# A change to a kernel

A Trainium2 kernel in raw Bass. Each change is traced through the code before it is run; then its result is given, and at the end why.

## The inputs

The reference program's inputs, by name, type and shape:

~~~text
x: float32 [16, 56, 256]
ctx_2048: float32 [16, 1500, 256]
L0_attn_w_qkv: float32 [768, 256]
L0_attn_w_out: float32 [256, 256]
L0_attn_w_c1: float32 [64, 256]
L0_attn_w_c2: float32 [1, 64]
L0_xattn_wq: float32 [256, 256]
L0_xattn_bq: float32 [256]
L0_xattn_wkv: float32 [512, 256]
L0_xattn_bkv: float32 [512]
L0_xattn_wp: float32 [256, 256]
L0_xattn_bp: float32 [256]
L0_ffn_gate_w: float32 [256, 8]
L0_ffn_gate_b: float32 [8]
L0_ffn_w1: float32 [8, 256, 1024]
L0_ffn_b1: float32 [8, 1024]
L0_ffn_w2: float32 [8, 1024, 256]
L0_ffn_b2: float32 [8, 256]
~~~

## The kernel

This version passes the check below. Parts that the changes do not touch are left out, as marked.

~~~python
from contextlib import ExitStack
import numpy as np
import concourse.bass as bass
from concourse import mybir
ALU = mybir.AluOpType
ACT = mybir.ActivationFunctionType
AX = mybir.AxisListType
F32 = mybir.dt.float32
F32R = mybir.dt.float32r
BF16 = mybir.dt.bfloat16
F16 = mybir.dt.float16
U32 = mybir.dt.uint32
I32 = mybir.dt.int32
B, S, D = 16, 56, 256
M = 1500
H, DH = 16, 16
E, F = 8, 1024
P = 128
CH = D // P
SP = 64
TILES = B * SP // P
HG = P // DH
PD = 2 * DH
KS = 3 * PD
KA = KS + 2
PAIRS = H // 2
QW = 2 * S
VW = DH + 1
CHUNKS, MC = 3, 500
MT = 125
TPC = MC // MT
UNITS = 4 * CHUNKS
FT = F // P
EARLY_W1, EARLY_W2 = 6, 3
A_STEPS = 15
GT = 2 * B * S // P + E - 1
DUMP = GT * P
EPS = 1e-5
ROUND = 12582912.0
SHIFT = 4096.0
MASKED = -1e30
BANK_S = 0
BANK_T = 3
BANK_O = 5
BANK_KV = 6
XG_BANK, Y_BANK = 0, 1
H_BANK, TH_BANK = 2, 4
BANK_A = 7
def decoder_layer(nc, x_tok, x_T, ctx_T, w_qkv_T, w_out_T, wq, bq_row, w_kv_T, bk_col, bv_row, wp, bp_row,
                  gate_w, gate_b_row, w1, b1, w2, b2, rope_cos, rope_sin, head_mask, pair_mask, causal, ident, iota_row, sel,
                  before, valid, dump, iota_tiles, out):
    with ExitStack() as ctx:
        def sb(name, shape, dt=F32):
            return ctx.enter_context(nc.sbuf_tensor(name, shape, dt))[:]
        def sem(name):
            return ctx.enter_context(nc.semaphore(name))
        ps = ctx.enter_context(nc.psum_tensor("ps", [P, 8, 512], F32))
# ... lines 58 to 87 left out
        def sb(name, shape, dt=F32):
            return attention.enter_context(nc.sbuf_tensor(name, shape, dt))[:]
# ... lines 90 to 104 left out
        v_sb = sb("v_sb", [P, 2, M // MT, H, VW])
# ... lines 106 to 203 left out
        unit_done = sem("unit_done")
        k_hi_done = sem("k_hi_done")
        unit_out = sem("unit_out")
        s_done = sem("s_done")
        max_done = sem("max_done")
# ... lines 209 to 213 left out
        exp_done = sem("exp_done")
# ... lines 215 to 247 left out
        a_y_done = sem("a_y_done")
        a_ln = sem("a_ln")
        a_rstd_done = sem("a_rstd_done")
        a_x1_done = sem("a_x1_done")
        a_x1_kept = sem("a_x1_kept")
        a_quant = sem("a_quant")
        a_xq_done = sem("a_xq_done")
        a_txq_done = sem("a_txq_done")
        a_xqT_done = sem("a_xqT_done")
        a_qp_done = sem("a_qp_done")
        a_q1_done = sem("a_q1_done")
        a_q_done = sem("a_q_done")
        a_tq_done = sem("a_tq_done")
        a_qhi_done = sem("a_qhi_done")
        a_qlo_done = sem("a_qlo_done")
        b_grid = sem("b_grid")
        b_oq_done = sem("b_oq_done")
        b_toq_done = sem("b_toq_done")
        b_oqT_done = sem("b_oqT_done")
        b_p_done = sem("b_p_done")
        b_sum = sem("b_sum")
        b_ln = sem("b_ln")
        b_rstd_done = sem("b_rstd_done")
        b_x2_done = sem("b_x2_done")
        b_x2_kept = sem("b_x2_kept")
        b_tx2_done = sem("b_tx2_done")
        b_x2T_done = sem("b_x2T_done")
        b_gate_done = sem("b_gate_done")
        b_lg_done = sem("b_lg_done")
        p_dve = sem("p_dve")
        p_pe = sem("p_pe")
        p_act = sem("p_act")
        w_in = [sem(f"w_in{e}") for e in range(E)]
        w_late = [sem(f"w_late{e}") for e in range(E)]
        w_ready = sem("w_ready")
        zeroed = sem("zeroed")
        scattered = sem("scattered")
        xg_in = sem("xg_in")
        b1_in = sem("b1_in")
        b2_in = sem("b2_in")
        y_out = sem("y_out")
        tx_done = sem("tx_done")
        xgT_done = sem("xgT_done")
        m1_done = sem("m1_done")
        hb_done = sem("hb_done")
        gelu_done = sem("gelu_done")
        th_done = sem("th_done")
        hT_act = sem("hT_act")
        hT_dve = sem("hT_dve")
        m2_done = sem("m2_done")
        y_ready = sem("y_ready")
        gathered = [sem(f"gathered{t}") for t in range(TILES)]
        f_sum = sem("f_sum")
        f_stat = sem("f_stat")
        f_var = sem("f_var")
        f_rstd = sem("f_rstd")
        f_out = sem("f_out")
        k_dram = nc.dram_tensor("k_dram", (CH, P, 2, MC), F16).ap()
        xs = nc.dram_tensor("xs", (DUMP + 2 * TILES * P, D), F32).ap()
        ys = nc.dram_tensor("ys", (GT * P, D), F32).ap()
        xs_tiles = xs[0:DUMP].rearrange("(g p) n -> g p n", p=P)
        ys_tiles = ys.rearrange("(g p) n -> g p n", p=P)
        FOR_KV = [(wkv_raw, w_kv_T), (bk_sb[:], bk_col), (bv_b[:], bv_row)]
        FOR_DEC = [(wqkv_sb[:], w_qkv_T), (cos_sb[:], rope_cos), (sin_sb[:], rope_sin), (id32[:], ident),
                   (hmask[:], head_mask), (pmask[:], pair_mask), (causal_sb[:], causal), (wout_sb[:], w_out_T)]
        SMALL = [(w_nat[0], wq), (w_nat[1], wp), (bq_b[:], bq_row), (bp_b[:], bp_row), (gw_sb[:], gate_w),
                 (gb_b[:], gate_b_row), (sel_sb[:], sel), (before32, before), (valid_sb[:], valid),
                 (dump_sb[:], dump), (iota_t[:], iota_tiles), (iota8[:], iota_row)]
        def unit_slots(slot):
            edges = [0, 2, 3, 5, 6, 8, 9, 11, UNITS]
            us = list(range(edges[slot - 1], edges[slot]))
            return us[:1], us[1:]
        B_SLOTS = {3: 0, 5: 1, 6: 2, 9: 3, 10: 4, 11: 5}
        A_AT = {s: s - 1 if s < 6 else s - 2 for s in range(1, 2 + A_STEPS) if s != 6}
        A_AT_ACT = {s: k for s, k in A_AT.items() if k not in (4, 9)} | {6: 4, 12: 9}
        block = ctx.enter_context(nc.Block())
        at = {}
        @block.vector
        def _(dve):
            V = nc.vector
            def quantise(src, am, s, rs, t1, dst, own, n, rows):
                shape = [P, rows, D]
                V.tensor_reduce(am, src, AX.X, ALU.max, apply_absolute_value=True).then_inc(own, 1)
                dve.wait_ge(own, n + 1)
                V.tensor_scalar(s, am, 1.0 / 127.0, 1e-8, ALU.mult, ALU.max).then_inc(own, 1)
                dve.wait_ge(own, n + 2)
                V.reciprocal(rs, s).then_inc(own, 1)
                dve.wait_ge(own, n + 3)
                V.tensor_tensor(t1, src, rs.unsqueeze(2).to_broadcast(shape), ALU.mult).then_inc(own, 1)
                dve.wait_ge(own, n + 4)
                V.tensor_scalar(t1, t1, ROUND, ROUND - 127.0, ALU.add, ALU.max).then_inc(own, 1)
                dve.wait_ge(own, n + 5)
                V.tensor_scalar(dst, t1, ROUND + 127.0, ROUND, ALU.min, ALU.subtract).then_inc(own, 1)
            dve.wait_ge(kv_in, 16 * len(FOR_KV))
            V.tensor_copy(wkv_hi[:], wkv_raw).then_inc(set_dve, 1)
            dve.wait_ge(set_dve, 1)
            V.tensor_tensor(wkv_lo[:], wkv_raw, wkv_hi[:].bitcast(F32), ALU.subtract).then_inc(set_dve, 1)
            def weights_to_int8(n):
                quantise(w_nat[n], w_am[:, :, n], w_s[:, :, n], w_rs[:, :, n], w_t[n], w_int[n], set_dve, 2 + 8 * n, CH)
                for c in range(CH):
                    V.tensor_scalar(w_diag[n][:, c], id32[:], w_s[:, c, n:n + 1], None, ALU.mult).then_inc(set_dve, 1)
            def ctx_hi_step(b, j, c, first=False):
                k = (CHUNKS * j + c) % 2
                dve.wait_ge(ctx_in[k], 8 * (CHUNKS * b + c - k) + 16)
                if not first:
                    dve.wait_ge(unit_done, 4 * (CHUNKS * b + c - 1))
                V.tensor_copy(ctx_hi[:, k], ctx_raw[:, k]).then_inc(ctx_hi_done, 1)
            def unit_step(b, par, u):
                c, g = u // 4, u % 4
                if g < 2:
                    dve.wait_ge(unit_done, UNITS * b + u + 1)
                    dve.wait_ge(k_hi_done, 2 * (CHUNKS * b + c) + g + 1)
                    V.scalar_tensor_tensor(k_two[:, g, 1], ps[:, BANK_KV, 0:MC], bk_sb[:, g:g + 1], k_two[:, g, 0],
                                           ALU.add, ALU.subtract).then_inc(unit_out, 1)
            def max_step(b, p):
                n = PAIRS * b + p + 1
                dve.wait_ge(s_done, n)
                V.tensor_reduce(negmax[0:QW], ps[0:QW, BANK_S:BANK_S + CHUNKS, 0:MC], AX.XY, ALU.max,
                                negate=True).then_inc(max_done, 1)
                dve.wait_ge(max_done, n)
                V.tensor_scalar(nm_row[0:QW, KS:KS + 1], negmax[0:QW], 1.0 / SHIFT, None, ALU.mult).then_inc(nm_hi_done, 1)
                dve.wait_ge(nm_hi_done, n)
                V.scalar_tensor_tensor(nm_row[0:QW, KS + 1:KA], negmax[0:QW], 1.0 / SHIFT, nm_row[0:QW, KS:KS + 1],
                                       ALU.mult, ALU.subtract).then_inc(nm_lo_done, 1)
            def o_step(b, par, t):
                rows = slice(SP * par, SP * par + S)
                dve.wait_ge(o_back_done, b + 1)
                o = ps[rows, BANK_O, 0:H * VW].rearrange("p (h d) -> p h d", d=VW)
                V.reciprocal(rsum[rows].unsqueeze(2), o[:, :, DH:VW]).then_inc(rsum_done, 1)
                dve.wait_ge(rsum_done, b + 1)
                dst = o_all[rows, bass.ds(t, 1)].rearrange("p a (h d) -> p (a h) d", h=H)
                V.tensor_tensor(dst, o[:, :, 0:DH], rsum[rows].unsqueeze(2).to_broadcast([S, H, DH]), ALU.mult).then_inc(o_read, 1)
                dve.wait_ge(o_read, b + 1)
                flat = o_all[rows, bass.ds(t, 1)].rearrange("p a n -> p (a n)")
                V.tensor_tensor(flat, flat, bv_b[rows], ALU.add).then_inc(o_done, 1)
            def a_step(k, t):
                if k == 0:
                    dve.wait_ge(a_qk_done, t + 1)
                    qk = ps[:, BANK_A].rearrange("p (h d) -> p h d", d=DH)
                    V.tensor_tensor(a_t1.rearrange("p (h d) -> p h d", d=DH), qk,
                                    cos_sb[:].unsqueeze(1).to_broadcast([P, 2 * H, DH]), ALU.mult).then_inc(a_rope_mul, 1)
                    qk2 = ps[:, BANK_A].rearrange("p (h i e) -> p h i e", i=DH // 2, e=2)
                    t2 = a_t2.rearrange("p (h i e) -> p h i e", i=DH // 2, e=2)
                    for e in range(2):
                        V.tensor_tensor(t2[:, :, :, e], qk2[:, :, :, 1 - e],
                                        sin_sb[:, e].unsqueeze(1).to_broadcast([P, 2 * H, DH // 2]), ALU.mult).then_inc(a_rope_mul, 1)
                    dve.wait_ge(a_rope_mul, 3 * t + 3)
                    V.tensor_tensor(a_t1, a_t1, a_t2, ALU.add).then_inc(a_rope, 1)
                elif k in (3, 4):
                    g = k - 3
                    dve.wait_ge(a_s_done, 2 * t + g + 1)
                    V.tensor_tensor(a_s[:, HG * g:HG * g + HG], ps[:, BANK_A].rearrange("p (h s) -> p h s", h=HG),
                                    causal_sb[:].unsqueeze(1).to_broadcast([P, HG, SP]), ALU.add).then_inc(a_masked, 1)
                    if g == 1:
                        dve.wait_ge(a_masked, 2 * t + 2)
                        V.tensor_reduce(a_mx[:], a_s, AX.X, ALU.max).then_inc(a_max_done, 1)
                        dve.wait_ge(a_max_done, t + 1)
                        V.tensor_tensor(a_s, a_s, a_mx[:].unsqueeze(2).to_broadcast([P, H, SP]), ALU.subtract).then_inc(a_sub_done, 1)
                elif k == 5:
                    dve.wait_ge(a_exp_done, t + 1)
                    V.tensor_reduce(a_sum[:], a_p.rearrange("p (h s) -> p h s", h=H), AX.X, ALU.add).then_inc(a_sum_done, 1)
                    dve.wait_ge(a_sum_done, t + 1)
                    V.reciprocal(a_rs[:], a_sum[:]).then_inc(a_rs_done, 1)
                elif k == 7:
                    dve.wait_ge(a_rs_done, t + 1)
                    dve.wait_ge(a_pv_done, t + 1)
                    for j in range(2):
                        rows = slice(SP * j, SP * j + SP)
                        src = ps[rows, BANK_A].rearrange("p (r j x) -> p r j x", r=PAIRS, j=2)[:, :, j]
                        V.tensor_tensor(a_o[rows].rearrange("p (r h d) -> p r h d", r=PAIRS, h=2),
                                        src.rearrange("p r (h d) -> p r h d", h=2),
                                        a_rs[rows].rearrange("p (r h) -> p r h", h=2).unsqueeze(3).to_broadcast([SP, PAIRS, 2, DH]),
                                        ALU.mult).then_inc(a_o_done, 1)
                elif k == 9:
                    dve.wait_ge(a_out_done, t + 1)
                    V.tensor_tensor(a_y, ps[:, BANK_A, 0:D], a_x[:], ALU.add).then_inc(a_y_done, 1)
                    dve.wait_ge(a_y_done, t + 1)
# ... lines 425 to 460 left out
            def kbd_part(j):
                dve.wait_ge(a_qkT_done, 1)
                for g in range(CH):
                    V.tensor_tensor(a_kbd[:, j, g], a_qkT[:, CH + g, SP * j:SP * j + SP].unsqueeze(1).to_broadcast([P, HG, SP]),
                                    hmask[:].unsqueeze(2).to_broadcast([P, HG, SP]), ALU.mult).then_inc(a_kbd_done, 1)
            def b_step(k, t):
                if k == 2:
                    dve.wait_ge(b_p_done, t + 1)
                    V.scalar_tensor_tensor(b_y, ps[:, BANK_A, 0:D], b_s[:], swp_b[:], ALU.mult, ALU.mult).then_inc(b_sum, 1)
                elif k == 5:
                    dve.wait_ge(b_gate_done, t + 1)
                    V.tensor_tensor(lg_all[:, bass.ds(t, 1)].rearrange("p a e -> p (a e)"), ps[:, BANK_A, 0:E], gb_b[:],
                                    ALU.add).then_inc(b_lg_done, 1)
                    dve.wait_ge(b_x2_kept, t + 1)
# ... lines 475 to 504 left out
            def unit_steps(b, j, us, ctx_on):
                for u in us:
                    unit_step(b, j, u)
                    if u % 4 == 3:
                        c = u // 4
                        if c == 0:
                            ctx_hi_step(b, j, 2)
                        elif ctx_on:
                            ctx_hi_step(b + 1, 1 - j, c - 1)
# ... lines 514 to 539 left out
            for k in range(A_STEPS):
                if k < UNITS:
                    unit_steps(0, 0, [k], True)
                a_step(k, 0)
# ... lines 544 to 570 left out
            def own(ins):
                ins.then_inc(p_dve, 1)
                n[0] += 1
            def settle():
                dve.wait_ge(p_dve, n[0])
# ... lines 576 to 636 left out
            for i, dst in enumerate((sel1, sel2)):
                own(V.tensor_tensor(dst, dst, slots, ALU.mult))
            settle()
            slot_f = sm8[:, 9].rearrange("p t e -> p (t e)")[:, 0:2 * TILES].rearrange("p (t k) -> p t k", k=2)
            for i, src in enumerate((sel1, sel2)):
                own(V.tensor_reduce(slot_f[:, :, i], src, AX.X, ALU.add))
            settle()
            own(V.tensor_tensor(slot_scatter[:], slot_f, dump_sb[:], ALU.add))
            at["slots"] = n[0]
            own(V.tensor_copy(slot_gather[:], slot_f))
            def bias_step(g, first=False):
                for i in range(2):
                    dve.wait_ge(m1_done, 2 * g + i + 1)
                    if i == 0:
                        dve.wait_ge(b1_in, 16 * (g + 1))
                        if not first:
                            dve.wait_ge(gelu_done, g)
                    V.tensor_tensor(hb[:, 512 * i:512 * i + 512], ps[:, H_BANK + i], b1_row[:, 512 * i:512 * i + 512],
                                    ALU.add).then_inc(hb_done, 1)
            def around(g, left=GT, first=False):
                dve.wait_ge(th_done, 2 * g + 2)
                V.tensor_copy(hT[:, 4:8], ps[:, TH_BANK + 1].rearrange("p (f n) -> p f n", f=4)).then_inc(hT_dve, 1)
                if left > 1:
                    bias_step(g + 1)
                dve.wait_ge(m2_done, g + 1)
                dve.wait_ge(b2_in, 16 * (g + 1))
                if not first:
                    dve.wait_ge(y_out, 16 * g)
                V.tensor_tensor(y_sb[:], ps[:, Y_BANK, 0:D], b2_row[:], ALU.add).then_inc(y_ready, 1)
            bias_step(0, True)
            around(0, first=True)
            with dve.Fori(1, GT - 3) as g:
                around(g)
            for left in (3, 2, 1):
                around(GT - left, left)
            def normalise(t):
                dve.wait_ge(f_rstd, t + 1)
                V.tensor_scalar(o_all[:, t], acc[:, t], mv8[:, t, 0:1], sm[:, 5, t:t + 1],
                                ALU.subtract, ALU.mult).then_inc(f_out, 1)
            for t in range(TILES):
                dve.wait_ge(gathered[t], 32)
                for k in range(2):
                    V.scalar_tensor_tensor(acc[:, t], got[:, k, t], comb[:, k, t:t + 1], acc[:, t], ALU.mult, ALU.add).then_inc(f_sum, 1)
                    dve.wait_ge(f_sum, 2 * t + k + 1)
                V.bn_stats(st8[:, t], acc[:, t]).then_inc(f_stat, 1)
                dve.wait_ge(f_stat, 2 * t + 1)
                V.bn_aggr(mv8[:, t], st8[:, t]).then_inc(f_stat, 1)
                dve.wait_ge(f_stat, 2 * t + 2)
                V.tensor_scalar(sm[:, 4, t:t + 1], mv8[:, t, 1:2], EPS, None, ALU.add).then_inc(f_var, 1)
                if t >= 3:
                    normalise(t - 3)
            for t in range(TILES - 3, TILES):
                normalise(t)
        @block.sync
        def _(sp):
            for dst, src in FOR_KV:
                sp.dma_start(dst, src[:]).then_inc(kv_in, 16)
            def load_x(t, first=False):
                if not first:
                    sp.wait_ge(a_y_done, t)
                sp.dma_start(a_x[:], x_tok[bass.ds(t, 1)].rearrange("a p n -> (a p) n")).then_inc(x_in, 16)
                sp.dma_start(a_xT[:], x_T[bass.ds(t, 1)].rearrange("a p c n -> (a p) c n")).then_inc(x_in, 16)
            def load_ctx(b, j, c, first=False):
                if not first:
                    sp.wait_ge(ctx_lo_done, CHUNKS * b + c - 1)
                sp.dma_start(ctx_raw[:, (CHUNKS * j + c) % 2], ctx_T[bass.ds(b, 1), c].rearrange("a p c n -> (a p) c n")).then_inc(ctx_in[(CHUNKS * j + c) % 2], 16)
            def k_chunk(b, par, c, ctx_next):
                for g in range(CH):
                    sp.wait_ge(unit_out, UNITS * b + 4 * c + g + 1)
                    sp.dma_start(k_dram[g], k_two[:, g]).then_inc(k_out[g], 16)
                    sp.wait_ge(k_out[g], 16 * (CHUNKS * b + c + 1))
                    for i, part in enumerate((0, 1, 0)):
                        sp.dma_start(k_st[PD * i:PD * i + PD, par, 4 * g:4 * g + 4, MC * c:MC * c + MC],
                                     k_dram[g, :, part].rearrange("(r d) n -> d r n", r=4)).then_inc(k_in[g], 16)
                    if g == 0 and ctx_next is not None:
                        load_ctx(ctx_next[0], ctx_next[1], c)
            load_ctx(0, 0, 0, True)
            load_x(0, True)
            for dst, src in FOR_DEC:
                sp.dma_start(dst, src[:]).then_inc(dec_in, 16)
            load_ctx(0, 0, 1, True)
            for dst, src in SMALL:
                sp.dma_start(dst, src[:]).then_inc(small_in, 16)
            load_ctx(0, 0, 2)
            sp.wait_ge(set_pool, 11)
            sp.dma_start(k_st[KS:KA].rearrange("p a r n -> p (a r) n")[:, 1:, 0:M],
                         k_st[KS:KA, 0, 0:1, 0:M].to_broadcast([KA - KS, 2 * PAIRS - 1, M])).then_inc(ones_in, 16)
            k_chunk(0, 0, 0, (1, 1))
            sp.wait_ge(set_pool, 5)
            sp.dma_start(xs_tiles.rearrange("g p n -> p g n"), zeros[:].unsqueeze(1).to_broadcast([P, GT, D])).then_inc(zeroed, 16)
            k_chunk(0, 0, 1, (1, 1))
            k_chunk(0, 0, 2, (1, 1))
            with sp.Fori(0, TILES - 1) as it:
                load_x(it + 1)
                for j in range(2):
                    for c in range(CHUNKS):
                        k_chunk(2 * it + 1 + j, 1 - j, c, (2 * it + 2 + j, j))
            for c in range(CHUNKS):
                k_chunk(B - 1, 1, c, None)
            sp.wait_ge(o_done, B)
            for e in range(EARLY_W1):
                sp.dma_start(w1_sb[:, e], w1[e]).then_inc(w_in[e], 16)
            sp.wait_ge(b_lg_done, TILES)
            sp.wait_ge(b_x2_kept, TILES)
            for e in range(EARLY_W2):
                sp.dma_start(w2_sb[:, e], w2[e]).then_inc(w_in[e], 16)
            def load_xg(g):
                sp.dma_start(xg[:], xs_tiles[bass.ds(g, 1)].rearrange("a p n -> (a p) n")).then_inc(xg_in, 16)
            def load_b1(g):
                e = sp.value_load(e_tab[0:1, bass.ds(g, 1)], min_val=0, max_val=E - 1)
                sp.dma_start(b1_row[:], b1[bass.ds(e, 1)].to_broadcast([P, F])).then_inc(b1_in, 16)
            def load_b2(g):
                e = sp.value_load(e_tab[0:1, bass.ds(g, 1)], min_val=0, max_val=E - 1)
                sp.dma_start(b2_row[:], b2[bass.ds(e, 1)].to_broadcast([P, D])).then_inc(b2_in, 16)
            sp.wait_ge(p_dve, at["tiles known"])
            load_b1(0)
            load_b2(0)
            sp.wait_ge(scattered, 16 * 2 * TILES)
            load_xg(0)
            sp.wait_ge(tx_done, 1)
            load_xg(1)
            sp.wait_ge(hb_done, 2)
            load_b1(1)
            sp.wait_ge(tx_done, 2)
            load_xg(2)
            def around(g, left=GT):
                if left > 2:
                    sp.wait_ge(hb_done, 2 * g + 4)
                    load_b1(g + 2)
                if left > 3:
                    sp.wait_ge(tx_done, g + 3)
                    load_xg(g + 3)
                sp.wait_ge(y_ready, g + 1)
                sp.dma_start(ys_tiles[bass.ds(g, 1)].rearrange("a p n -> (a p) n"), y_sb[:]).then_inc(y_out, 16)
                if left > 1:
                    load_b2(g + 1)
            with sp.Fori(0, GT - 3) as g:
# ... lines 774 to 797 left out
            def ctx_lo_step(b, j, c, first=False):
                if not first:
                    pool.wait_ge(unit_done, 4 * (CHUNKS * b + c - 1))
                k = (CHUNKS * j + c) % 2
                pool.wait_ge(ctx_hi_done, CHUNKS * b + c + 1)
                nc.gpsimd.tensor_tensor(ctx_lo[:, k], ctx_raw[:, k], ctx_hi[:, k].bitcast(F32),
                                        ALU.subtract).then_inc(ctx_lo_done, 1)
            def kbd_step(t, batches=(0, 1)):
                pool.wait_ge(a_qkT_done, t + 1)
                for g in range(CH):
                    for j in batches:
                        nc.gpsimd.tensor_tensor(
                            a_kbd[:, j, g],
                            a_qkT[:, CH + g, SP * j:SP * j + SP].unsqueeze(1).to_broadcast([P, HG, SP]),
                            hmask[:].unsqueeze(2).to_broadcast([P, HG, SP]), ALU.mult).then_inc(a_kbd_done, 1)
            def rstd_step(t):
                pool.wait_ge(a_ln, 3 * t + 3)
                nc.gpsimd.tensor_tensor(a_rstd[:], a_ve[:], neg_half[:, 0:1], ALU.pow).then_inc(a_rstd_done, 1)
            def b_rstd_step(t):
                pool.wait_ge(b_ln, 3 * t + 3)
                nc.gpsimd.tensor_tensor(b_rstd[:], b_ve[:], neg_half[:, 0:1], ALU.pow).then_inc(b_rstd_done, 1)
            def qbd_step(t, j, h, first=False):
                if j == 0:
                    pool.wait_ge(a_qlo_done, 2 * t + h + 1)
                if not first and h == 0:
                    pool.wait_ge(st_done, CHUNKS * PAIRS * (2 * t + j - 1))
                nc.gpsimd.tensor_tensor(
                    qbd[0:KS, j, 4 * h:4 * h + 4],
                    q_st[:, 4 * h:4 * h + 4, SP * j:SP * j + S].unsqueeze(2).to_broadcast([KS, 4, 2, S]),
                    pmask[:].unsqueeze(1).unsqueeze(3).to_broadcast([KS, 4, 2, S]), ALU.mult).then_inc(qbd_done, 1)
# ... lines 828 to 837 left out
            pool.wait_ge(set_pe, 5)
            nc.gpsimd.memset(v_sb[:, 1, :, :, DH:VW], 1.0).then_inc(ones_v, 1)
            for j in range(2):
                for h in range(2):
                    qbd_step(0, j, h, True)
            def iteration(it, t_before):
                ctx_lo_step(2 * it + 1, 1, 1)
                kbd_step(it + 1)
                ctx_lo_step(2 * it + 1, 1, 2)
                ctx_lo_step(2 * it + 2, 0, 0)
                if t_before is not None:
                    b_rstd_step(t_before)
                ctx_lo_step(2 * it + 2, 0, 1)
                rstd_step(it + 1)
                ctx_lo_step(2 * it + 2, 0, 2)
                ctx_lo_step(2 * it + 3, 1, 0)
                for j in range(2):
                    for h in range(2):
                        qbd_step(it + 1, j, h)
            iteration(0, None)
            with pool.Fori(1, TILES - 1) as it:
                iteration(it, it - 1)
            ctx_lo_step(B - 1, 1, 1)
            ctx_lo_step(B - 1, 1, 2)
            b_rstd_step(TILES - 2)
            b_rstd_step(TILES - 1)
            pool.wait_ge(zeroed, 16)
            pool.wait_ge(p_dve, at["slots"])
            for t in range(TILES):
                for k in range(2):
                    nc.gpsimd.indirect_dma_start(
                        out=xs, out_offset=bass.IndirectOffsetOnAxis(ap=slot_scatter[:, t, k:k + 1], axis=0),
                        in_=acc[:, t], in_offset=None).then_inc(scattered, 16)
            for e in range(E):
                ahead = e + 1
                if EARLY_W2 <= ahead < E:
                    if ahead >= EARLY_W1:
                        nc.gpsimd.dma_start(w1_sb[:, ahead], w1[ahead]).then_inc(w_late[ahead], 16)
                    nc.gpsimd.dma_start(w2_sb[:, ahead], w2[ahead]).then_inc(w_late[ahead], 16)
                early = (e < EARLY_W1) + (e < EARLY_W2)
                if early:
                    pool.wait_ge(w_in[e], 16 * early)
                if early < 2:
                    pool.wait_ge(w_late[e], 16 * (2 - early))
                nc.gpsimd.memset(w_mark[:, e:e + 1], 0.0).then_inc(w_ready, 1)
            pool.wait_ge(y_out, 16 * GT)
            def last_rstd(t):
                pool.wait_ge(f_var, t + 1)
                nc.gpsimd.tensor_tensor(sm[:, 5, t:t + 1], sm[:, 4, t:t + 1], neg_half[:, 0:1], ALU.pow).then_inc(f_rstd, 1)
            for t in range(TILES):
                for k in range(2):
                    nc.gpsimd.indirect_dma_start(
                        out=got[:, k, t], out_offset=None, in_=ys,
                        in_offset=bass.IndirectOffsetOnAxis(ap=slot_gather[:, t, k:k + 1], axis=0)).then_inc(gathered[t], 16)
                if t >= 3:
                    last_rstd(t - 3)
            for t in range(TILES - 3, TILES):
                last_rstd(t)
        @block.scalar
        def _(act):
            def copy(dst, src):
                return nc.scalar.copy(dst, src)
            def weights_step(n):
                act.wait_ge(set_pe, 2 * n + 2)
                copy((wqqT, wpqT)[n][:], ps[:, BANK_S + n].bitcast(BF16)[:, 0:CH * D].rearrange("p (c n) -> p c n", c=CH)).then_inc(set_act, 1)
                act.wait_ge(set_pe, 2 * n + 3)
                copy((swq_b, swp_b)[n][:], ps[:, BANK_T + n, 0:D]).then_inc(set_act, 1)
            def k_hi_step(b, u):
                c, g = u // 4, u % 4
                if not (isinstance(b, int) and b == 0 and c == 0):
                    act.wait_ge(k_in[g], 48 * (CHUNKS * b + c))
                act.wait_ge(unit_done, UNITS * b + u + 1)
                nc.scalar.activation(k_two[:, g, 0], ps[:, BANK_KV, 0:MC], ACT.Identity,
                                     bias=bk_sb[:, g:g + 1]).then_inc(k_hi_done, 1)
            def v_step(b, par, u):
                c, g = u // 4, u % 4
                m = TPC * c + 2 * (g - 2)
                act.wait_ge(unit_done, UNITS * b + u + 1)
                copy(v_sb[0:MT, par, m:m + 2, :, 0:DH],
                     ps[0:MT, BANK_KV].rearrange("p (t h d) -> p t h d", t=2, h=H)).then_inc(unit_out, 1)
            def units(b_next, par, us):
                for u in us:
                    if u % 4 < 2:
                        k_hi_step(b_next, u)
                    else:
                        v_step(b_next, par, u)
            def row_step(b, par, p):
                act.wait_ge(row_done, PAIRS * b + p + 1)
                copy(qbd[KS:KA, par, p], ps[KS:KA, BANK_T:BANK_T + 2, TPC * QW:TPC * QW + S]).then_inc(row_out, 1)
            def exp_step(b, p, g):
                n = CHUNKS * p + g
                act.wait_ge(st_done, CHUNKS * PAIRS * b + n + 1)
                nc.scalar.activation(pT[0:MT, p % 2, TPC * g:TPC * g + TPC],
                                     ps[0:MT, BANK_T + n % 2, 0:TPC * QW].rearrange("p (t n) -> p t n", t=TPC),
                                     ACT.Exp).then_inc(exp_done, 1)
            def oT_step(b, half):
                act.wait_ge(pv_done, PAIRS * b + 4 * half + 4)
                copy(oT_sb[:, 4 * half:4 * half + 4], ps[:, BANK_O, 0:4 * QW].rearrange("p (c n) -> p c n", c=4)).then_inc(oT_done, 1)
            def a_step(k, t):
                if k == 1:
                    act.wait_ge(a_v_done, t + 1)
                    for j in range(2):
                        for hp in range(2):
                            src = ps[SP * j:SP * j + SP, BANK_A, 0:D].rearrange("p (r h d) -> p r h d", r=PAIRS, h=2)
                            copy(a_vb[SP * hp:SP * hp + SP, :, j, DH * hp:DH * hp + DH], src[:, :, hp]).then_inc(a_vb_done, 1)
                elif k == 2:
                    act.wait_ge(a_tqk_done, t + 1)
                    copy(a_qkT, ps[:, BANK_A].rearrange("p (c n) -> p c n", c=4)).then_inc(a_qkT_done, 1)
                elif k == 4:
                    act.wait_ge(a_sub_done, t + 1)
                    nc.scalar.activation(a_p, a_p, ACT.Exp).then_inc(a_exp_done, 1)
                elif k in (5, 6):
                    act.wait_ge(a_tp_done, 2 * t + k - 4)
                    copy(a_pT[:, 4 * (k - 5):4 * (k - 5) + 4], ps[:, BANK_A].rearrange("p (c n) -> p c n", c=4)).then_inc(a_pT_done, 1)
                elif k == 8:
                    act.wait_ge(a_to_done, t + 1)
                    copy(a_oT, ps[:, BANK_A, 0:D].rearrange("p (c n) -> p c n", c=CH)).then_inc(a_oT_done, 1)
                elif k == 9:
                    act.wait_ge(a_x1_done, t + 1)
                    copy(x1_all[:, bass.ds(t, 1)].rearrange("p a n -> p (a n)"), a_x1).then_inc(a_x1_kept, 1)
                elif k == 11:
                    act.wait_ge(a_txq_done, t + 1)
                    copy(a_xqT[:], ps[:, BANK_A].bitcast(BF16)[:, 0:D].rearrange("p (c n) -> p c n", c=CH)).then_inc(a_xqT_done, 1)
                elif k in (13, 14):
                    h = k - 13
                    act.wait_ge(a_tq_done, 2 * t + h + 1)
                    copy(q_st[:, 4 * h:4 * h + 4], ps[0:KS, BANK_A].rearrange("p (r n) -> p r n", r=4)).then_inc(a_qhi_done, 1)
            def b_step(k, t):
                if k == 1:
                    act.wait_ge(b_toq_done, t + 1)
                    copy(b_oqT, ps[:, BANK_A].bitcast(BF16)[:, 0:D].rearrange("p (c n) -> p c n", c=CH)).then_inc(b_oqT_done, 1)
                elif k == 4:
                    act.wait_ge(b_tx2_done, t + 1)
                    copy(b_x2T, ps[:, BANK_A, 0:D].rearrange("p (c n) -> p c n", c=CH)).then_inc(b_x2T_done, 1)
                    copy(acc[:, bass.ds(t, 1)].rearrange("p a n -> p (a n)"), b_x2).then_inc(b_x2_kept, 1)
            def batch(b, j, t_next, units_on, t_before):
                for slot in range(1, PAIRS + 1):
                    p = slot - 1
                    early, late = unit_slots(slot) if units_on else ([], [])
                    row_step(b, j, p)
                    exp_step(b, p, 0)
                    exp_step(b, p, 1)
                    if t_next is not None:
                        a_step(A_AT_ACT.get(PAIRS * j + slot, -1), t_next)
                    units(b + 1, 1 - j, early)
                    exp_step(b, p, 2)
                    if slot == 1 and not (isinstance(b, int) and b == 0):
                        oT_step(b - 1, 1)
                    elif slot == 5:
                        oT_step(b, 0)
                    if t_before is not None:
                        b_step(B_SLOTS.get(PAIRS * j + slot, -1), t_before)
                    units(b + 1, 1 - j, late)
            act.wait_ge(kv_in, 16 * len(FOR_KV))
            for k in range(A_STEPS):
                if k < UNITS:
                    units(0, 0, [k])
                a_step(k, 0)
                if k in (4, 6):
                    weights_step(k // 2 - 2)
            batch(0, 0, 1, True, None)
            batch(1, 1, 1, True, None)
            with act.Fori(1, TILES - 1) as it:
                batch(2 * it, 0, it + 1, True, it - 1)
                batch(2 * it + 1, 1, it + 1, True, it - 1)
            batch(B - 2, 0, None, True, TILES - 2)
            batch(B - 1, 1, None, False, TILES - 2)
            oT_step(B - 1, 1)
            for k in range(6):
                b_step(k, TILES - 1)
            act.wait_ge(p_dve, at["gaps"])
            nc.scalar.activation(sm[:, 8], sm[:, 7], ACT.Exp).then_inc(p_act, 1)
            def xgT_step(g):
                act.wait_ge(tx_done, g + 1)
                copy(xgT[:], ps[:, XG_BANK, 0:D].rearrange("p (c n) -> p c n", c=CH)).then_inc(xgT_done, 1)
            def gelu_step(g):
                act.wait_ge(hb_done, 2 * g + 2)
                nc.scalar.activation(hg[:], hb[:], ACT.Gelu_apprx_tanh).then_inc(gelu_done, 1)
            def around(g, left=GT):
                act.wait_ge(th_done, 2 * g + 1)
                copy(hT[:, 0:4], ps[:, TH_BANK].rearrange("p (f n) -> p f n", f=4)).then_inc(hT_act, 1)
                if left > 1:
                    gelu_step(g + 1)
                if left > 2:
                    xgT_step(g + 2)
            xgT_step(0)
            gelu_step(0)
            xgT_step(1)
            with act.Fori(0, GT - 3) as g:
                around(g)
            for left in (3, 2, 1):
                around(GT - left, left)
        @block.tensor
        def _(pe):
            mm = nc.tensor.matmul
            def transpose(dst, src, n):
                return nc.tensor.transpose(dst, src, (id16 if src.dtype == BF16 else id32)[0:n, 0:n])
            def weights_step(n):
                pe.wait_ge(set_pool, 14)
                pe.wait_ge(set_dve, 2 + 8 * n + 6)
                for g in range(CH):
                    for c in range(CH):
                        last = transpose(ps[:, BANK_S + n].bitcast(BF16)[:, c * D + g * P:c * D + g * P + P],
                                         w_int[n][:, g, c * P:c * P + P], P)
                last.then_inc(set_pe, 1)
                pe.wait_ge(set_dve, 2 + 8 * n + 8)
                mm(ps[:, BANK_T + n, 0:D], ones[:], w_diag[n].rearrange("p c n -> p (c n)"), start=True, stop=True).then_inc(set_pe, 1)
            SPLIT = ((0, 0), (0, 1), (1, 0))
            def unit(b, j, u, first=False):
                c, g = u // 4, u % 4
                place = (CHUNKS * j + c) % 2
                cs, ws = (ctx_hi, ctx_lo), (wkv_hi, wkv_lo)
                pe.wait_ge(ctx_lo_done, CHUNKS * b + c + 1)
                if not first:
                    pe.wait_ge(unit_out, UNITS * b + u)
                if g < 2:
                    for i, (x, w) in enumerate(SPLIT):
                        for k in range(CH):
                            last = mm(ps[:, BANK_KV, 0:MC], ws[w][:, k, P * g:P * g + P], cs[x][:, place, k, :],
                                      start=(i == 0 and k == 0), stop=(i == 2 and k == CH - 1))
                else:
                    for m in range(2):
                        a = MT * (2 * (g - 2) + m)
                        for i, (x, w) in enumerate(SPLIT):
                            for k in range(CH):
                                last = mm(ps[0:MT, BANK_KV, D * m:D * m + D], cs[x][:, place, k, a:a + MT], ws[w][:, k, D:2 * D],
                                          start=(i == 0 and k == 0), stop=(i == 2 and k == CH - 1))
                last.then_inc(unit_done, 1)
            def scores(b, j, p, first=False):
                if p % 4 == 0:
                    pe.wait_ge(k_in[p // 4], 48 * CHUNKS * (b + 1))
                    pe.wait_ge(qbd_done, 2 * b + p // 4 + 1)
                if not first:
                    pe.wait_ge(max_done, PAIRS * b + p)
                for c in range(CHUNKS):
                    last = mm(ps[0:QW, BANK_S + c, 0:MC], qbd[0:KS, j, p].rearrange("p h s -> p (h s)"),
                              k_st[0:KS, j, p, MC * c:MC * c + MC], start=True, stop=True)
                last.then_inc(s_done, 1)
            def shift_row(b, p):
                pe.wait_ge(nm_lo_done, PAIRS * b + p + 1)
                if not (isinstance(b, int) and b == 0 and p == 0):
                    pe.wait_ge(exp_done, CHUNKS * (PAIRS * b + p))
                for hp in range(2):
                    last = mm(ps[0:KA, BANK_T + hp, TPC * QW:TPC * QW + S], nm_row[0:QW], id_f16[0:QW, S * hp:S * hp + S],
                              start=True, stop=True)
                last.then_inc(row_done, 1)
            def scores_T(b, j, p, g):
                n = CHUNKS * p + g
                if g == 0:
                    pe.wait_ge(row_out, PAIRS * b + p + 1)
                if isinstance(b, int) and b == 0 and n == 0:
                    pe.wait_ge(ones_in, 16)
                if not (isinstance(b, int) and b == 0 and n < 2):
                    pe.wait_ge(exp_done, CHUNKS * PAIRS * b + n - 1)
                for i in range(TPC):
                    a = MC * g + MT * i
                    last = mm(ps[:, BANK_T + n % 2, QW * i:QW * i + QW], k_st[:, j, p, a:a + P],
                              qbd[:, j, p].rearrange("p h s -> p (h s)"), start=True, stop=True)
                last.then_inc(st_done, 1)
            def pv(b, j, p):
                if p == 0:
                    pe.wait_ge(unit_out, UNITS * (b + 1))
                    if not (isinstance(b, int) and b == 0):
                        pe.wait_ge(o_read, b)
                    if isinstance(b, int) and b == 1:
                        pe.wait_ge(ones_v, 1)
                if p == PAIRS // 2:
                    pe.wait_ge(oT_done, 2 * b + 1)
                pe.wait_ge(exp_done, CHUNKS * (PAIRS * b + p + 1))
                for hp in range(2):
                    for m in range(M // MT):
                        i = m % TPC
                        last = mm(ps[32 * i:32 * i + VW, BANK_O, QW * (p % 4) + S * hp:QW * (p % 4) + S * hp + S],
                                  v_sb[0:MT, j, m, 2 * p + hp], pT[0:MT, p % 2, m, S * hp:S * hp + S],
                                  start=(m < TPC), stop=(m >= M // MT - TPC))
                last.then_inc(pv_done, 1)
            def o_back(b, j):
                pe.wait_ge(oT_done, 2 * b + 2)
                for h in range(H):
                    last = mm(ps[SP * j:SP * j + S, BANK_O, VW * h:VW * h + VW], oT_sb[:, h // 2, S * (h % 2):S * (h % 2) + S],
                              sel_sb[:, 0:VW], start=True, stop=True)
                last.then_inc(o_back_done, 1)
            def a_step(k, t, first=False):
                A = ps[:, BANK_A]
# ... lines 1122 to 1190 left out
            def b_step(k, t, beside=False):
                A = ps[:, BANK_A]
# ... lines 1193 to 1220 left out
            def b_over(k, t):
                if k in (1, 2, 4, 5):
                    pe.wait_ge({1: b_oqT_done, 2: b_sum, 4: b_x2T_done, 5: b_lg_done}[k], 3 * t + 1 if k == 2 else t + 1)
# ... lines 1224 to 1257 left out
            for k in range(A_STEPS):
                if k < UNITS:
                    unit(0, 0, k, k == 0)
                if k == 0:
# ... lines 1262 to 1282 left out
            def expert_of(g):
                e = pe.value_load(e_tab[0:1, bass.ds(g, 1)], min_val=0, max_val=E - 1)
                pe.wait_ge(w_ready, e + 1)
                return e
            def tx(g):
                pe.wait_ge(xg_in, 16 * (g + 1))
                for c in range(CH):
                    last = transpose(ps[:, XG_BANK, P * c:P * c + P], xg[:, P * c:P * c + P], P)
                last.then_inc(tx_done, 1)
            def m1(g, e, i, first=False):
                if i == 0:
                    pe.wait_ge(xgT_done, g + 1)
                if not first:
                    pe.wait_ge(hb_done, 2 * g - 1 + i)
                for c in range(CH):
                    last = mm(ps[:, H_BANK + i], xgT[:, c],
                              w1_sb[:, bass.ds(e, 1), c, 512 * i:512 * i + 512].rearrange("p a n -> p (a n)"),
                              start=(c == 0), stop=(c == CH - 1))
                last.then_inc(m1_done, 1)
            def th(g):
                pe.wait_ge(gelu_done, g + 1)
                for f in range(FT):
                    last = transpose(ps[:, TH_BANK + f // 4, P * (f % 4):P * (f % 4) + P], hg[:, P * f:P * f + P], P)
                    if f % 4 == 3:
                        last.then_inc(th_done, 1)
            def m2(g, e, first=False):
                pe.wait_ge(hT_act, g + 1)
                pe.wait_ge(hT_dve, g + 1)
                if not first:
                    pe.wait_ge(y_ready, g)
                for f in range(FT):
                    last = mm(ps[:, Y_BANK, 0:D], hT[:, f],
                              w2_sb[:, bass.ds(e, 1), f].rearrange("p a n -> p (a n)"), start=(f == 0), stop=(f == FT - 1))
                last.then_inc(m2_done, 1)
            def around(g, left=GT, first=False):
                if left > 1:
                    e_next = expert_of(g + 1)
                    m1(g + 1, e_next, 0)
                th(g)
                if left > 1:
                    m1(g + 1, e_next, 1)
                if left > 2:
                    tx(g + 2)
                m2(g, expert_of(g), first)
# ... lines 1327 to 1337 left out
def dump_rows():
    row, tile, choice = np.ogrid[0:P, 0:TILES, 0:2]
    return np.where(row % SP < S, 0, DUMP + (choice * TILES + tile) * P + row).astype(np.float32)
def tables():
# ... lines 1342 to 1350 left out
    return {"rope_cos": cos, "rope_sin": np.ascontiguousarray(sin_pair), "head_mask": head, "pair_mask": pair, "causal": causal,
            "ident": np.eye(P, dtype=np.float32), "sel": np.tile(np.eye(32, dtype=np.float32), (P // 32, 1)),
# ... lines 1353 to 1356 left out
def kernel(x, ctx_2048, L0_attn_w_qkv, L0_attn_w_out, L0_attn_w_c1, L0_attn_w_c2, L0_xattn_wq, L0_xattn_bq,
# ... lines 1358 to 1361 left out
    def halves(a):
        return a.reshape(-1, P, a.shape[-1]).transpose(1, 0, 2)
    def rows(v):
        return np.broadcast_to(v.reshape(1, -1), (P, v.size))
# ... lines 1366 to 1384 left out
    args = {k: nc.dram_tensor(k, v.shape, mybir.dt.from_np(v.dtype), kind="ExternalInput").ap() for k, v in arrays.items()}
    out = nc.dram_tensor("out", (B, S, D), F32, kind="ExternalOutput").ap()
# ... lines 1387 to 1390 left out
~~~

## The check

Each version is built for the chip and then run in the instruction-level simulator with its race detector on. The run must end, and the outputs must be finite and agree with the reference within bounds. A version can fail by a data race, a semaphore race, a deadlock, NaN or inf, wrong values, a read of memory that it has not written, or a refusal by the build. The simulator fills memory that was never written with NaN and refuses most reads of bytes that still belong to an earlier tile.

## Change 1, to the kernel above

~~~diff
--- before.py
+++ after.py
@@ -313,6 +313,7 @@
         SMALL = [(w_nat[0], wq), (w_nat[1], wp), (bq_b[:], bq_row), (bp_b[:], bp_row), (gw_sb[:], gate_w),
                  (gb_b[:], gate_b_row), (sel_sb[:], sel), (before32, before), (valid_sb[:], valid),
                  (dump_sb[:], dump), (iota_t[:], iota_tiles), (iota8[:], iota_row)]
+        ORDER = ((0, 2, 1, 3), (0, 1, 2, 3), (0, 2, 1, 3))
         def unit_slots(slot):
             edges = [0, 2, 3, 5, 6, 8, 9, 11, UNITS]
             us = list(range(edges[slot - 1], edges[slot]))
@@ -353,7 +354,7 @@
                     dve.wait_ge(unit_done, 4 * (CHUNKS * b + c - 1))
                 V.tensor_copy(ctx_hi[:, k], ctx_raw[:, k]).then_inc(ctx_hi_done, 1)
             def unit_step(b, par, u):
-                c, g = u // 4, u % 4
+                c, g = u // 4, ORDER[u // 4][u % 4]
                 if g < 2:
                     dve.wait_ge(unit_done, UNITS * b + u + 1)
                     dve.wait_ge(k_hi_done, 2 * (CHUNKS * b + c) + g + 1)
@@ -702,7 +703,7 @@
                 sp.dma_start(ctx_raw[:, (CHUNKS * j + c) % 2], ctx_T[bass.ds(b, 1), c].rearrange("a p c n -> (a p) c n")).then_inc(ctx_in[(CHUNKS * j + c) % 2], 16)
             def k_chunk(b, par, c, ctx_next):
                 for g in range(CH):
-                    sp.wait_ge(unit_out, UNITS * b + 4 * c + g + 1)
+                    sp.wait_ge(unit_out, UNITS * b + 4 * c + ORDER[c].index(g) + 1)
                     sp.dma_start(k_dram[g], k_two[:, g]).then_inc(k_out[g], 16)
                     sp.wait_ge(k_out[g], 16 * (CHUNKS * b + c + 1))
                     for i, part in enumerate((0, 1, 0)):
@@ -903,21 +904,21 @@
                 act.wait_ge(set_pe, 2 * n + 3)
                 copy((swq_b, swp_b)[n][:], ps[:, BANK_T + n, 0:D]).then_inc(set_act, 1)
             def k_hi_step(b, u):
-                c, g = u // 4, u % 4
+                c, g = u // 4, ORDER[u // 4][u % 4]
                 if not (isinstance(b, int) and b == 0 and c == 0):
                     act.wait_ge(k_in[g], 48 * (CHUNKS * b + c))
                 act.wait_ge(unit_done, UNITS * b + u + 1)
                 nc.scalar.activation(k_two[:, g, 0], ps[:, BANK_KV, 0:MC], ACT.Identity,
                                      bias=bk_sb[:, g:g + 1]).then_inc(k_hi_done, 1)
             def v_step(b, par, u):
-                c, g = u // 4, u % 4
+                c, g = u // 4, ORDER[u // 4][u % 4]
                 m = TPC * c + 2 * (g - 2)
                 act.wait_ge(unit_done, UNITS * b + u + 1)
                 copy(v_sb[0:MT, par, m:m + 2, :, 0:DH],
                      ps[0:MT, BANK_KV].rearrange("p (t h d) -> p t h d", t=2, h=H)).then_inc(unit_out, 1)
             def units(b_next, par, us):
                 for u in us:
-                    if u % 4 < 2:
+                    if ORDER[u // 4][u % 4] < 2:
                         k_hi_step(b_next, u)
                     else:
                         v_step(b_next, par, u)
@@ -1044,7 +1045,7 @@
                 mm(ps[:, BANK_T + n, 0:D], ones[:], w_diag[n].rearrange("p c n -> p (c n)"), start=True, stop=True).then_inc(set_pe, 1)
             SPLIT = ((0, 0), (0, 1), (1, 0))
             def unit(b, j, u, first=False):
-                c, g = u // 4, u % 4
+                c, g = u // 4, ORDER[u // 4][u % 4]
                 place = (CHUNKS * j + c) % 2
                 cs, ws = (ctx_hi, ctx_lo), (wkv_hi, wkv_lo)
                 pe.wait_ge(ctx_lo_done, CHUNKS * b + c + 1)
~~~

### Trace

1. The hunks in order.
- Hunk 1 adds the Python table `ORDER`: chunks 0 and 2 map positions 0,1,2,3 to g = 0,2,1,3; chunk 1 stays 0,1,2,3.
- Hunk 2, vector `unit_step`: g comes from `ORDER`. It touches `k_two`, BANK_KV, `k_hi_done` and `unit_out`.
- Hunk 3, sync `k_chunk`: the `unit_out` threshold uses `ORDER[c].index(g)`.
- Hunk 4, scalar `k_hi_step`, `v_step` and the choice in `units`: `k_two`, `v_sb`, `k_in`, `unit_out`.
- Hunk 5, tensor `unit`: g from `ORDER`, operands `wkv_*`, `ctx_*`, bank 6.
No buffer, shape or semaphore is added.

2. Agreement of the four engines on who serves a position. Chunk 0: u=0 gives g=0 (K, scalar then vector); u=1 gives g=2 (V, scalar); u=2 gives g=1 (K); u=3 gives g=3 (V). Chunk 1: u=4,5 are K 0,1 and u=6,7 are V. Chunk 2: u=8 K0, u=9 V2, u=10 K1, u=11 V3. `units` tests `ORDER[u // 4][u % 4] < 2`, vector tests `g < 2`, tensor tests `g < 2`. Each position gets exactly one `unit_out` increment, 12 per batch, so `UNITS * (b + 1)` in `pv` still means every unit.

3. Can a `unit_out` wait be met by the wrong increment? Tensor does `pe.wait_ge(unit_out, UNITS * b + u)` before unit u, and scalar and vector wait on `unit_done` at u+1. Therefore increment u+1 cannot occur before increment u has been seen. In sync, for b=0: chunk 0 waits for 1 (g=0) and 3 (g=1); chunk 1 waits for 5 and 6; chunk 2 waits for 9 and 11. Values 1, 3, 5, 6, 9, 11 are the increments of u=0, 2, 4, 5, 8, 10, all K increments by vector. For b=15, chunk 2: 180+8+1=189 and 191, again u=8 and u=10. The thresholds are exact.

4. `k_hi_done` has threshold `2 * (CHUNKS * b + c) + g + 1`. That needs g=0 before g=1 within each chunk, and all three rows of `ORDER` have it. For b=0: 1, 2, 3, 4, 5, 6 at u=0, 2, 4, 5, 8, 10. Scalar produces them in that order. The vector read of bank 6 follows the scalar read through this wait, so no two engines are in the bank together; the next unit waits for `unit_out`.

5. Is `k_two[:, g]` overwritten while a DMA reads it? Scalar waits `k_in[g] >= 48 * (CHUNKS * b + c)`. Sync issues the three loads into `k_st` only after `k_out[g]`, so this value implies that the read of `k_two` and the previous use of `k_dram[g]` are over. At u=5 scalar needs `k_in[1] >= 48`, which comes from u=2 through `unit_out` 3. At u=10 it needs 96, from u=5. Both producers precede. The next three increments on `k_in[1]` need the scalar write that follows the wait, so no later increment can meet it.

6. The K data of g=1 now reaches `k_st` later for chunks 0 and 2 and never earlier, so a write over the previous same-parity batch is no closer than before. Its reader `scores` at p=4 waits `k_in[1] >= 48 * CHUNKS * (b + 1)`, all three chunks. The reader is held by count, not by slot.

7. The V data of g=2 is the dangerous move: it is written earlier. `unit_slots(1)` gives early [0], late [1]; `unit_slots(2)` gives [2]. `v_step` for m=0,1 of `v_sb[:, 1 - j]` moves from slot 2 to the end of slot 1. Does `pv` of batch b-1 still read that parity? Its p=7 product may run in slot 1 of batch b, since scalar has `oT_step(b - 1, 1)` there. That step waits `pv_done >= PAIRS * (b - 1) + 8`, the last `pv` of batch b-1. In scalar's `batch`, the call stands before `units(b + 1, 1 - j, late)`, and u=1 is in `late`. For b=1, the wait is 8, then batch 2's V is written into parity 0. For b=14, the wait is 112, then batch 15's V goes to parity 1. Had u=1 been early, nothing printed would have held it. As it is, the wait covers it.

8. Batch 0 skips `oT_step`, and writes `v_sb[:, 1]` for batch 1. No `pv` has read parity 1 yet. The pool memset there waits `set_pe >= 5`, which suggests scratch storage under it. Scalar waits `set_pe >= 2*1+3 = 5` in `weights_step(1)` at k=6 of its prologue, before `batch(0, ...)`. The memset touches columns DH:VW, the copy 0:DH: disjoint bytes. The aliases themselves are in lines left out; scalar has at least the same wait as the memset.

9. In the prologue `v_step(0, 0, 1)` writes `v_sb[:, 0]` at k=1 rather than k=2. It waits `unit_done >= 2`, after the first K and V products. Scalar's weight work comes at k=4 and 6, later than either position, so only an alias in omitted declarations could matter. None is visible.
For chunk 2, u=9 is early in slot 7: the same parity was already released in slot 1.

10. Does context storage survive? `ctx_hi_step` and `ctx_lo_step` wait `unit_done` at multiples of 4, meaning whole chunks; permuting inside a chunk changes no such count. `unit_steps` still triggers at `u % 4 == 3`, regardless of g.

11. Is there a cycle? Vector now serves K at u=2 (slot 2 early) and u=10 (slot 7 late), rather than u=1 and u=9. Early K at u=5 and 8 and late K at u=4 were already forms of this schedule. Sync's `load_ctx` between g=0 and g=1 of global chunk n waits `ctx_lo_done >= n+2`, hence `ctx_lo` of chunk n+1. Its `unit_done` threshold is 4n and its `ctx_hi` was issued after chunk n-1. Neither needs g=1 of chunk n, so this wait does not close a loop. The tensor and vector `batch` bodies are left out, so their exact interleaving cannot be walked.

12. PSUM flags: K units start once over columns 0:500; V units run group m=0 to its end, then m=1 in other columns. The Trainium skill's page on PSUM says that a start clears bits and not data over the bank, so the finished m=0 sums survive. Order between units does not matter because each begins with start.

13. Weighing: mapping, thresholds and buffer reuse all agree. The riskiest new access is the V write of u=1 in slot 1 against the previous batch's last `pv`; `act.wait_ge(pv_done, PAIRS * b + 4 * half + 4)` in `oT_step(b - 1, 1)` closes it. The remaining doubt is the unseen interleaving and aliases. The forecast is a pass.

Verdict before the run: it passes the check (chance of passing: 88 in 100).

### Result

The version passed the check. It also gave the right result on a Trainium2 chip.

## Why change 1 passed

A near version failed with a data race:

~~~text
RaceCondition: Single-core race (core 0)
WRITE(v_sb) without proper synchronization with prior op READ(v_sb) which is PE instruction #637, but this WRITE is only synchronized with PE instructions through #632.
Prior Instruction I-3965 :  PE Matmult wait:S[exp_done]>=24 out=[dt.float32@ps_set+2896:[[4096, 17], [1, 56]]] in=[dt.float32@pT_set+1344:[[2688, 125], [1, 56]], dt.float32@v_sb_set+238:[[6528, 125], [1, 17]]] start_tensor_calc=True stop_tensor_calc=False tile_size=(128, 32) tile_position=(0, 0) 
[cut]
~~~

From that version to this one:

~~~diff
--- before.py
+++ after.py
@@ -314,5 +314,5 @@
                  (gb_b[:], gate_b_row), (sel_sb[:], sel), (before32, before), (valid_sb[:], valid),
                  (dump_sb[:], dump), (iota_t[:], iota_tiles), (iota8[:], iota_row)]
-        ORDER = ((2, 0, 1, 3), (0, 1, 2, 3), (0, 2, 1, 3))
+        ORDER = ((0, 2, 1, 3), (0, 1, 2, 3), (0, 2, 1, 3))
         def unit_slots(slot):
             edges = [0, 2, 3, 5, 6, 8, 9, 11, UNITS]
~~~

The change moves the g=2 V unit of chunk 0 from u=2 to u=1, so `v_step` overwrites storage that an earlier batch read sooner than before. `v_sb` has two parities. In batch b scalar writes V of batch b+1 into the parity that batch b-1 used, and the last `pv` of b-1 may still be reading it. `unit_slots(1)` puts u=0 in early and u=1 in late. Scalar calls `oT_step(b - 1, 1)` between them, and its `act.wait_ge(pv_done, PAIRS * b + 4 * half + 4)` requires all eight `pv` calls of batch b-1. The write at u=1 is therefore ordered.

The near version has `(2, 0, 1, 3)`: V sits at u=0, before that wait. Its message names the reader: `exp_done` >= 24 is 3 × 8, so `pv` of batch 0, p=7. Offset 238 is 14 × 17, head 14, m=0, parity 0. The likely writer, which the message does not locate, is the V step for batch 2 during batch 1, slot 1. It was synchronized with PE only through #632, while the reader is #637, so the step's own `unit_done` wait does not cover that matmul.

The rule that a write must be ordered after earlier reads comes from the message; the protecting order comes from the code. K order within each chunk stays 0 then 1, and the sync thresholds 1, 3, 5, 6, 9, 11 match the K increments.

The trace in hindsight. The forecast was right, and by the real cause. Step 7 decided it: it found the reuse of `v_sb`, recounted the waits as 8 for b=1 and 112 for b=14, and named the early place as the unsafe one. The near run confirms that danger for V at u=0; u=1 placed early was not run. Steps 8 and 9 left storage aliases open, and step 11 left the tensor and vector interleaving open, all on left-out lines. The simulator pass settles these for the checker, and the separate chip run gave the right result.

To carry over. When units are reordered within fixed slots, check for each buffer write that moves earlier whether it still stands after the wait that releases the buffer's previous reader on the writing engine, since early and late in one slot can lie on opposite sides of it.
